# A change to a kernel

A Trainium2 kernel in raw Bass. Each change is traced through the code before it is run; then its result is given, and at the end why.

## The inputs

From the reference program:

~~~python
kernel_name = 'mk_gnn_preln_d4_gnn_r32_75b07d'
~~~

The reference program's inputs, by name, type and shape:

~~~text
x: float32 [3125, 256]
src: int32 [50000]
dst: int32 [50000]
edge_attr_3: float32 [50000, 3]
edge_attr_64: float32 [50000, 64]
edge_weight: float32 [50000]
L0_gnn_W: float32 [256, 256]
L0_gnn_a_l: float32 [1, 4, 64]
L0_gnn_a_r: float32 [1, 4, 64]
L1_gnn_W1: float32 [256, 256]
L1_gnn_b1: float32 [256]
L1_gnn_W2: float32 [256, 256]
L1_gnn_b2: float32 [256]
L2_gnn_W_edge: float32 [64, 256]
L2_gnn_W_rel: float32 [256, 256]
L2_gnn_b_rel: float32 [256]
L2_gnn_W_root: float32 [256, 256]
L2_gnn_gamma: float32 [256]
L2_gnn_beta: float32 [256]
L2_gnn_W_res: float32 [256, 256]
L3_gnn_W1e: float32 [3, 515, 256]
L3_gnn_b1e: float32 [3, 256]
L3_gnn_ge: float32 [3, 256]
L3_gnn_oe: float32 [3, 256]
L3_gnn_W2e: float32 [3, 256, 256]
L3_gnn_b2e: float32 [3, 256]
L3_gnn_W1n: float32 [3, 512, 256]
L3_gnn_b1n: float32 [3, 256]
L3_gnn_gn: float32 [3, 256]
L3_gnn_on: float32 [3, 256]
L3_gnn_W2n: float32 [3, 256, 256]
L3_gnn_b2n: float32 [3, 256]
~~~

## The kernel

This version passes the check below. Parts that the changes do not touch are left out, as marked.

~~~python
from contextlib import ExitStack
import concourse.bass as bass
# ... lines 3 to 8 stand in the diff
N, D, E = 3125, 256, 50000
P = 125
T = N // P
HEADS = 4
HD = D // HEADS
G = 2
RING = 4
CAP = G * 128
MOST = (E + T * (CAP - 1)) // CAP
UNITS = -(-MOST // RING) * RING
BLOCKS = UNITS * G
# ... lines 20 to 25 stand in the diff
BIG = 1e30
ALPHA = 0.2
EPS = 1e-5
S3 = 3
def turns(eng, total, ring, head, depth, step):
    assert head % ring == 0 and head >= depth
    end = total - total % ring
    for v in range(head):
        step(v, v % ring, lambda lag: v >= lag)
    with eng.Fori(head // ring, end // ring) as lap:
        for r in range(ring):
            step(lap * ring + r, r, lambda lag: True)
    for v in range(end, total + depth):
        step(v, v % ring, lambda lag: 0 <= v - lag < total)
def wait_past(eng, sem, value):
    if isinstance(value, int) and value <= 0:
        return
    eng.wait_ge(sem, value)
class Chain:
    def __init__(self, eng, sem):
        self.eng, self.sem, self.n = eng, sem, 0
    def link(self, ins):
        ins.then_inc(self.sem, 1)
        self.n = self.n + 1
        self.eng.wait_ge(self.sem, self.n)
    def at(self, n):
        self.n = n
    def loop(self, end, per, body):
        base = self.n
# ... lines 55 to 58 left out
def build(nc, x, src, dst, edge_attr_3, edge_attr_64, edge_weight, L0_gnn_W, L0_gnn_a_l, L0_gnn_a_r,
# ... lines 60 to 68 left out
    with ExitStack() as ctx:
        def sb(name, shape, dt=F32):
            return ctx.enter_context(nc.sbuf_tensor(name, shape, dt))
        def sem(name):
            return ctx.enter_context(nc.semaphore(name))
        X = sb("X", [P, T * D])
        KEEP = sb("KEEP", [P, T * D])
        Y = sb("Y", [P, T * D])
        ACC = sb("ACC", [P, T * AW])
        BT = sb("BT", [128, T * D])
        HL = sb("HL", [P, T * HEADS])
        MX = sb("MX", [P, T * HEADS])
        HM = sb("HM", [P, T * 2 * HEADS])
# ... lines 82 to 89 left out
        EPSC = sb("EPSC", [128, 1])
        DH = sb("DH", [128, BLOCKS * HW])
        SH = sb("SH", [128, BLOCKS * 2])
        DIDX = sb("DIDX", [128, BLOCKS], I32)
        SIDX = sb("SIDX", [128, BLOCKS], I32)
        DTILE = sb("DTILE", [1, UNITS], I32)
# ... lines 96 to 101 stand in the diff
        WA = sb("WA", [128, 2 * D])
        WB = sb("WB", [128, 2 * D])
        WC = sb("WC", [128, 2 * D])
        WD = sb("WD", [128, 2 * D])
        WF = sb("WF", [128, 2 * D])
        WE = sb("WE", [128, D])
        BIAS = sb("BIAS", [P, 8 * D])
        ALR = BIAS[:, 0:2 * D]
        gidx = sb("gidx", [128, RING * G], I32)
        gat = sb("gat", [128, RING, G, AW])
        oh = sb("oh", [128, RING, G, 128])
        ohw = sb("ohw", [128, 2, G, P])
        ohT = sb("ohT", [128, RING, G * 128])
        msg = sb("msg", [128, RING, G, AW])
        small = sb("small", [128, 64])
        wide = sb("wide", [P, 4, AW])
# ... lines 118 to 125 stand in the diff
        mask = Y[:, 4 * EC:5 * EC]
        prefix = Y[:, 5 * EC:6 * EC]
        ones_row = Y[:, 6 * EC:7 * EC]
        raw = {"dst": Y[:, 7 * EC:8 * EC].bitcast(I32), "src": Y[:, 8 * EC:9 * EC].bitcast(I32)}
# ... lines 130 to 148 left out
        base = sb("base", [P, T])
        tile_f = Y[0:1, 15 * EC:15 * EC + UNITS]
        inputs_in = sem("inputs_in")
        consts = sem("consts")
# ... lines 153 to 162 left out
        apart = sem("apart")
# ... lines 164 to 167 left out
        chain_b = sem("chain_b")
# ... lines 169 to 179 left out
        gidx_ready = sem("gidx_ready")
        landed = [sem(f"landed{r}") for r in range(RING)]
        oh_ready = sem("oh_ready")
        part_ready = sem("part_ready")
        acc_done = sem("acc_done")
        max_oh = sem("max_oh")
        max_neg = sem("max_neg")
        max_rows = sem("max_rows")
        max_done = sem("max_done")
        oh_turned = sem("oh_turned")
        ohT_ready = sem("ohT_ready")
# ... lines 191 to 193 left out
        msgs = sem("msgs")
        msg_relu = sem("msg_relu")
        msg_stats = sem("msg_stats")
        msg_sd = sem("msg_sd")
# ... lines 198 to 202 left out
        recip = sem("recip")
        ohw_ready = sem("ohw_ready")
# ... lines 205 to 210 left out
        ROWS = ["l0", "l0", "l1a", "l1b", "l2in", "l3in", "next0", "next1"]
        SCATTERS = ["deg", "l0", "l1a", "l1b", "l2", "e0", "e1", "e2"]
        GATHERS = ["max", "l0", "l1a", "l1b", "l2", "e0", "e1", "e2"]
        def laps(v, r, ring):
            return v // ring if isinstance(v, int) else (v - r) // ring
# ... lines 216 to 221 left out
        def tile(A, t, lo=0, hi=None, w=D):
# ... lines 223 to 225 left out
        def bias(k):
            return BIAS[:, k * D:(k + 1) * D]
        def hold(eng, s, value):
            wait_past(eng, s, value)
# ... lines 230 to 236 stand in the diff
        LAST = 2
        ROWS_TOTAL = [row_dmas(len(ROWS), r) for r in range(2)]
        block = ctx.enter_context(nc.Block())
# ... lines 240 to 262 left out
        def await_init(eng):
            eng.wait_ge(weights_in, 16 * len(INIT))
        def await_tables(eng, s):
# ... lines 266 to 271 stand in the diff
        @block.sync
        def _(sp):
            def load(out_, in_, s):
                sp.dma_start(out_, in_).then_inc(s, 16)
# ... lines 276 to 282 left out
            sp.wait_ge(blanked, 4)
# ... lines 284 to 288 left out
            def attrs(v, r, on):
                wait_past(sp, scattered[r], laps(v, r, 2) * 16 * CH)
# ... lines 291 to 294 left out
            for r in range(2):
                sp.wait_ge(scattered[r], EC // CH // 2 * 16 * CH)
            load(DH[:, :].rearrange("p (b c) -> p b c", c=HW),
                 by_dst.rearrange("(p b) c -> p b c", p=128)[:, :, 0:HW], lists_in["dst"])
            for r in range(2):
# ... lines 300 to 307 stand in the diff
            def unit_attrs(v, r, on):
                if not isinstance(v, int) or v >= RING:
                    sp.wait_ge(oh_turned, UNITS + v - RING + 1)
                sp.dma_start(attr_slot(r).rearrange("p (g c) -> p g c", g=G), by_dst.rearrange("(p b) c -> p b c", p=128)
                             [:, bass.ds(v * G, G), HW:REC]).then_inc(attrs_in[r], 16)
            sp.wait_ge(projected, T * (PHASES.index("l2in") + 1))
            turns(sp, UNITS, RING, RING, 0, unit_attrs)
# ... lines 315 to 328 stand in the diff
            sp.dma_start(out.rearrange("(t p) n -> p t n", p=P),
                         X[:, :].rearrange("p (t n) -> p t n", t=T)).then_inc(out_done, 16)
            sp.wait_ge(out_done, 16)
            for r in range(2):
                sp.wait_ge(rows_out[r], ROWS_TOTAL[r])
        @block.gpsimd
        def _(pool):
            pool.iota(IOTA[:, :], pattern=[[1, UNITS]], base=0, channel_multiplier=0,
                      allow_small_or_imprecise_dtypes=True).then_inc(consts, 1)
# ... lines 338 to 344 stand in the diff
                               pattern=[[1, 128]], channel_multiplier=-1).then_inc(consts, 1)
            def copies_done(n):
                pool.wait_ge(turn_ready, n)
                pool.sem_inc(apart, 1)
            pool.wait_ge(placed, 1)
            pool.wait_ge(blank_out, 16 * (BLOCKS // 22 + 1))
            def to_dst(v, r, on):
                if not isinstance(v, int) or v >= 2:
                    pool.wait_ge(scattered[r], laps(v, r, 2) * 16 * CH)
                pool.wait_ge(attr_landed[r], (laps(v, r, 2) + 1) * 16)
                pool.sem_inc(apart, 1)
                pool.tensor_copy(record[:, r, :, 0:HW], header[:, bass.ds(v * CH * HW, CH * HW)]
                                 .rearrange("p (j c) -> p j c", c=HW)).then_inc(turn_ready, 1)
# ... lines 358 to 381 left out
            def gather(name, table, width, index):
                q = GATHERS.index(name)
                used, before = USERS[name]
                if q:
                    last, n = USERS[GATHERS[q - 1]]
                    pool.wait_ge(last, n + UNITS)
# ... lines 388 to 397 stand in the diff
                            gat[:, r, g, AW - width:AW] if width == HEADS else gat[:, r, g, 0:width], None, table,
                            bass.IndirectOffsetOnAxis(ap=gidx[:, r * G + g:r * G + g + 1], axis=0)
                            ).then_inc(landed[r], 16)
                turns(pool, UNITS, RING, RING, 0, unit)
            pool.wait_ge(lists_ready["src"], 1)
            await_rows(pool, "l0")
# ... lines 404 to 410 left out
            for s in range(S3):
                await_rows(pool, "l3in" if s == 0 else f"next{s - 1}")
                gather(f"e{s}", rows, D, DIDX)
        @block.scalar
        def _(act):
            def roots(k):
                act.wait_ge(moments, k)
                act.activation(SD[:, :], MV[:, :].rearrange("p (t c) -> p t c", c=2)[:, :, 1], ACT.Sqrt,
                               bias=EPSC[0:P, :]).then_inc(rooted, 1)
            def project(name, A=KEEP, w=D, func=ACT.Copy, row_source=None):
                k = PHASES.index(name) * T
                km = MAKES.index(name) * T if name in MAKES else 0
                def step(t, r, on):
                    if on(0):
                        if name in MAKES:
                            act.wait_ge(made, km + t + 1)
                        hold(act, turned, k + t - 1)
                        act.activation(staged[:, r, :], tile(A, t, 0, D, w), func).then_inc(staged_in, 1)
                    if on(1):
                        o = (r + 1) % 2
                        act.wait_ge(turned, k + t)
                        wait_past(act, projected, k + t - 2)
                        act.activation(hT[:, o, :], psum[o][:, 0:2 * P], ACT.Copy).then_inc(turned_in, 1)
                    if row_source is not None and on(3):
                        act.wait_ge(drawn, k + t - 2)
                        row_source(t - 3, (r + 1) % 2)
                turns(act, T, 2, 4, 3, step)
            def rows_from(A, w=D):
                def go(t, r):
                    act.dma_start(rows[bass.ds(t * P, P), :], tile(A, t, 0, D, w)).then_inc(rows_out[r], 16)
                return go
            def rows_h_from(t, r):
                act.dma_start(rows_h[bass.ds(t * P, P), :], wide[:, r, :]).then_inc(rows_out[r], 16)
# ... lines 444 to 450 stand in the diff
                act.wait_ge(max_oh, v + 1)
                act.wait_ge(landed[r], (laps(v, r, RING) + 1) * 16 * G)
                wait_past(act, max_rows, v - 1)
                for h in range(HEADS):
                    for g in range(G):
                        ins = act.activation(cand[:, r % 2, h, g, :], oh[:, r, g, 0:P], ACT.Identity,
                                             bias=gat[:, r, g, D + h:D + h + 1])
                ins.then_inc(max_neg, 1)
            turns(act, UNITS, RING, RING, 0, candidates)
            def attend(v, r, on):
# ... lines 461 to 473 stand in the diff
            roots(2)
            project("l1a", func=ACT.Relu, row_source=rows_from(Y))
            project("l1b", row_source=rows_from(Y))
            roots(3)
            project("l2in", func=ACT.Relu, row_source=rows_from(KEEP))
            def attrs_in_sbuf(v, r, on):
                act.wait_ge(oh_turned, UNITS + v + 1)
                act.activation(ohT[:, r, 0:128], psum[r % 2][:, 0:128], ACT.Copy).then_inc(ohT_ready, 1)
            turns(act, UNITS, RING, RING, 0, attrs_in_sbuf)
            act.wait_ge(acc_done, UNITS * (SCATTERS.index("l2") + 1))
            project("l2out", ACC, AW)
            act.wait_ge(bn_sqsum, 2)
            act.activation(wide[:, 1, 0:D], wide[:, 1, 0:D], ACT.Sqrt, bias=EPSC[0:P, :]).then_inc(rooted, 1)
            roots(4)
            project("l3in", func=ACT.Relu, row_source=rows_staged)
            for s in range(S3):
                q = TURNS_BEFORE_E + s * UNITS
                def edge_net(v, r, on):
# ... lines 492 to 508 stand in the diff
                roots(5 + s)
                project(f"node{s}")
                if s < S3 - 1:
                    act.wait_ge(drawn, T * PHASES.index(f"next{s}"))
                    project(f"next{s}", ACC, AW, row_source=rows_staged)
        @block.vector
        def _(dve):
            ca, cb, cu = Chain(dve, chain_a), Chain(dve, chain_b), Chain(dve, chain_u)
            link = ca.link
            flat = msg[:, :, :, :].rearrange("p r g c -> p (r g c)")
            dve.memset(flat, 0.0).then_inc(blanked, 1)
            dve.memset(SH[:, :], 0.0).then_inc(blanked, 1)
            dve.wait_ge(blanked, 2)
# ... lines 522 to 528 stand in the diff
            link(dve.memset(ones_row, 1.0))
            link(dve.memset(header, 0.0))
            for name in ("dst", "src"):
                link(dve.tensor_copy(key_of[name], raw[name]))
# ... lines 533 to 590 left out
            def normalize(A, t):
                return dve.tensor_scalar(tile(KEEP, t), tile(A, t), mv(t, 0), RS[:, bass.ds(t, 1)],
                                         ALU.subtract, ALU.mult)
            def project(name, make, per_make, draw, per_draw, before=None):
                k = PHASES.index(name) * T
                a0, b0 = ca.n, cb.n
                def step(t, r, on):
                    if make is not None and on(0):
                        ca.at(a0 + t * per_make)
                        make(t).then_inc(made, 1)
                    if on(2):
                        dve.wait_ge(projected, k + t - 1)
                        if before is not None:
                            b, per = before
                            wait_past(dve, rows_out[r], row_dmas(b, r) + 16 * per * laps(t - 2, r, 2))
                        wait_past(dve, drawn, k + t - 2)
                        dve.sem_inc(apart, 1)
                        cb.at(b0 + (t - 2) * per_draw)
                        draw(t - 2, r).then_inc(drawn, 1)
                turns(dve, T, 2, 4, 2, step)
                ca.at(a0 + T * per_make if make is not None else a0)
                cb.at(b0 + T * per_draw)
            def product(r, j):
                return (psum[2 + r][0:P, (j % 2) * D:(j % 2 + 1) * D] if j < 2 else psum[4 + r][0:P, 0:D])
            ca.loop(T, 3, lambda t: stats(X, t))
            dve.sem_inc(moments, 1)
            rstd(1)
            await_init(dve)
            def draw_h(t, r):
# ... lines 620 to 623 left out
                dve.sem_inc(apart, 1)
                cb.link(dve.tensor_reduce(HL[:, bass.ds(t * HEADS, HEADS)],
                                          wide[:, 2, 0:D].rearrange("p (h f) -> p h f", h=HEADS), AX_X, ALU.add))
                cb.link(dve.tensor_tensor(wide[:, 2, 0:D], hrow, ALR[:, D:2 * D], ALU.mult))
# ... lines 628 to 633 stand in the diff
                for g in range(G):
                    col = (v * G + g) * hw
                    ins = dve.tensor_scalar(dest[:, r, g, 0:P], IOTA[:, 0:P], head_[:, bass.ds(col, 1)],
                                            None if scale is None else scale(v, g), ALU.is_equal,
                                            *([] if scale is None else [ALU.mult]))
                return ins
            def accumulate(q, v, r, table, width, A=ACC, aw=AW):
                dve.wait_ge(part_ready, q + v + 1)
                t = load_tile(table, v)
                wait_past(dve, acc_done, q + v)
                dve.tensor_tensor(A[:, bass.ds(t * aw, width)], psum[6 + r % 2][0:P, 0:width],
                                  A[:, bass.ds(t * aw, width)], ALU.add).then_inc(acc_done, 1)
# ... lines 646 to 661 left out
            def maxima(v, r, on):
                if on(0):
                    for g in range(G):
                        ins = dve.tensor_scalar(oh[:, r, g, 0:P], IOTA[:, 0:P], SH[:, bass.ds((v * G + g) * 2, 1)],
                                                -BIG, ALU.not_equal, ALU.mult)
                    ins.then_inc(max_oh, 1)
                if on(3):
                    dve.wait_ge(max_rows, v - 2)
                    wait_past(dve, max_done, v - 3)
                    for k in range(2):
                        ins = dve.tensor_reduce(
# ... lines 673 to 676 left out
                    dve.sem_inc(apart, 1)
                    t = load_tile(STILE, v - 3)
                    dve.tensor_tensor(MX[:, bass.ds(t * HEADS, HEADS)], wide[:, 3, D:AW],
                                      MX[:, bass.ds(t * HEADS, HEADS)], ALU.max).then_inc(max_done, 1)
# ... lines 681 to 683 left out
            hm = HM[:, :].rearrange("p (t c) -> p t c", c=2 * HEADS)
            hl = HL[:, :].rearrange("p (t h) -> p t h", h=HEADS)
            mx = MX[:, :].rearrange("p (t h) -> p t h", h=HEADS)
# ... lines 687 to 698 stand in the diff
                    for g in range(G):
                        ins = dve.tensor_tensor(
                            msg[:, o, g, 0:D].rearrange("p (h f) -> p h f", h=HEADS),
                            gat[:, o, g, 0:D].rearrange("p (h f) -> p h f", h=HEADS),
                            msg[:, o, g, D:AW].unsqueeze(2).broadcast_to([128, HEADS, HD]), ALU.mult)
                    ins.then_inc(msgs, 1)
                if on(2):
                    o = (r + 2) % RING
                    dve.wait_ge(mid_ready, v - 1)
                    dve.wait_ge(landed[o], (UNITS // RING + laps(v - 2, o, RING) + 1) * 16 * G)
                    cu.at(UNITS + (v - 2) * 3)
                    hs = psum[2 + r % 2][:, 0:G * 8].rearrange("p (g c) -> p g c", g=G)
                    e = small[:, o * 8:o * 8 + 8].rearrange("p (g h) -> p g h", g=G)
                    cu.link(dve.tensor_tensor(e, hs[:, :, 0:HEADS], gat[:, o, :, D:AW], ALU.add))
# ... lines 713 to 719 stand in the diff
            accs = ACC[:, :].rearrange("p (t c) -> p t c", c=AW)
            rden = RDEN[:, :].rearrange("p (t h) -> p t h", h=HEADS)
            link(dve.tensor_scalar(rden, accs[:, :, D:AW], 1e-16, None, ALU.add))
# ... lines 723 to 757 left out
            def convolved(t, b, relu):
                link_ = ca.link
# ... lines 760 to 784 left out
            def edge_messages(v, r, on):
                if on(2):
# ... lines 787 to 789 left out
                    for g in range(G):
                        ins = dve.tensor_tensor(msg[:, o, g, 0:D], psum[2 + 2 * (o % 2) + g][:, 0:D],
# ... lines 792 to 803 left out
            mean, scale = wide[:, 0, 0:D], wide[:, 1, 0:D]
            dve.wait_ge(bn_sum, 1)
            link(dve.tensor_scalar(mean, psum[6][0:P, 0:D], 1.0 / N, None, ALU.mult))
            def squares(t):
                ca.link(dve.tensor_tensor(tile(KEEP, t), tile(KEEP, t), mean, ALU.subtract))
                dve.tensor_tensor(tile(Y, t), tile(KEEP, t), tile(KEEP, t), ALU.mult).then_inc(bn_sq, 1)
# ... lines 810 to 812 left out
            dve.sem_inc(bn_sqsum, 1)
# ... lines 814 to 816 left out
            def add_bn(t):
                ca.link(dve.tensor_tensor(tile(KEEP, t), tile(KEEP, t), scale, ALU.mult))
                ca.link(dve.tensor_tensor(tile(KEEP, t), tile(KEEP, t), bias(6), ALU.add))
                ca.link(dve.tensor_tensor(tile(X, t), tile(X, t), tile(KEEP, t), ALU.add))
                stats(X, t)
# ... lines 822 to 845 stand in the diff
                        for g in range(G):
                            ins = dve.bn_stats(small[:, 16 + g * 6:22 + g * 6], msg[:, o, g, 0:D])
                        cu.at(cu0 + (v - 3))
                        cu.link(ins)
# ... lines 850 to 871 stand in the diff
                await_nets(dve, s)
                def summed(t):
                    link_ = ca.link
                    dve.sem_inc(apart, 1)
# ... lines 876 to 883 left out
                def draw_mix(t, r):
                    cb.link(dve.tensor_tensor(tile(KEEP, t), product(r, 0), tile(Y, t), ALU.add))
                    cb.link(dve.tensor_scalar(tile(KEEP, t), tile(KEEP, t), 0.0, None, ALU.max))
                    dve.sem_inc(apart, 1)
# ... lines 888 to 890 left out
                    dve.sem_inc(apart, 1)
                    return dve.tensor_copy(MV[:, bass.ds(t * 2, 2)], AG[:, :])
                project(f"mix{s}", None, 0, draw_mix, 4)
                dve.wait_ge(drawn, T * (PHASES.index(f"mix{s}") + 1))
                dve.sem_inc(moments, 1)
                rstd(7 + s)
                def normed(t):
                    dve.sem_inc(apart, 1)
# ... lines 899 to 903 left out
                def draw_last(t, r):
                    cb.link(dve.tensor_tensor(acc(t), product(r, 0), bias(7), ALU.add))
                    return dve.tensor_tensor(tile(X, t), acc(t), tile(X, t), ALU.add)
# ... lines 907 to 920 stand in the diff
                pe.matmul(psum[2][:, 0:T], ONES[0:P, :], count[:, :], start=True, stop=True)
                pe.matmul(psum[3][0:P, 0:T], LTRI[0:P, 0:P], count[:, :], start=True, stop=True).then_inc(prefixed, 1)
            def project(name, weights, extra=None):
                k = PHASES.index(name) * T
                def step(t, r, on):
                    if on(0):
                        pe.wait_ge(staged_in, k + t + 1)
                        wait_past(pe, turned_in, k + t - 1)
                        for c in range(2):
                            ins = pe.transpose(psum[r][:, c * P:(c + 1) * P], staged[:, r, c * 128:(c + 1) * 128],
                                               IDENT[0:P, 0:P])
                        ins.then_inc(turned, 1)
                    if on(1):
                        o = (r + 1) % 2
                        pe.wait_ge(turned_in, k + t)
                        wait_past(pe, drawn, k + t - 2)
                        for j, W in enumerate(weights):
                            place = psum[2 + o][0:P, j * D:(j + 1) * D] if j < 2 else psum[4 + o][0:P, 0:D]
                            for c in range(2):
                                ins = pe.matmul(place, hT[:, o, c * P:(c + 1) * P], Wc(W, c), start=(c == 0), stop=(c == 1))
                        ins.then_inc(projected, 1)
                    if extra is not None and on(3):
                        pe.wait_ge(drawn, k + t - 2)
                        extra(t - 3)
                turns(pe, T, 2, 4, 3 if extra else 1, step)
            await_init(pe)
            project("l0", [W0])
            def scatter(q, v, r, lhs, rhs, width, ready, value):
                pe.wait_ge(ready, value)
                wait_past(pe, acc_done, q + v - 1)
                for g in range(G):
                    ins = pe.matmul(psum[6 + r % 2][0:P, 0:width], lhs(g), rhs(g), start=(g == 0), stop=(g == G - 1))
                return ins.then_inc(part_ready, 1)
            def await_gather(name, v, r):
                pe.wait_ge(landed[r], (GATHERS.index(name) * (UNITS // RING) + laps(v, r, RING) + 1) * 16 * G)
# ... lines 956 to 960 left out
            def maxima(v, r, on):
                pe.wait_ge(max_neg, v + 1)
                wait_past(pe, max_done, v - 1)
                for h in range(HEADS):
                    for g in range(G):
                        ins = pe.transpose(
                            psum[2 + 2 * (r % 2) + h // 2][0:P, (h % 2) * 256 + g * 128:(h % 2) * 256 + g * 128 + 128],
# ... lines 968 to 978 stand in the diff
                    o = (r + 2) % RING
                    pe.wait_ge(ohT_ready, v - 1)
# ... lines 981 to 996 stand in the diff
                def unit(v, r, on):
                    await_gather(name, v, r)
                    scatter(q, v, r, lambda g: oh[:, r, g, 0:P], lambda g: gat[:, r, g, 0:D], D, oh_ready, q + v + 1)
# ... lines 1000 to 1004 left out
            def edge_messages(v, r, on):
                if on(0):
                    pe.wait_ge(attrs_in[r], (laps(v, r, RING) + 1) * 16)
                    wait_past(pe, ohT_ready, UNITS + v - 1)
                    pe.transpose(psum[r % 2][:, 0:128], attr_slot(r), IDENT[:, :]).then_inc(oh_turned, 1)
                if on(1):
                    o = (r + 3) % RING
                    pe.wait_ge(ohT_ready, UNITS + v)
                    wait_past(pe, msgs, UNITS + v - 2)
                    for g in range(G):
                        ins = pe.matmul(psum[2 + 2 * (o % 2) + g][:, 0:D], ohT[g * EA:(g + 1) * EA, o, 0:128],
# ... lines 1016 to 1023 left out
            def bn_sums(t):
                ins = pe.matmul(psum[6][0:P, 0:D], ONES[0:P, 0:P], tile(KEEP, t), start=isinstance(t, int) and t == 0,
                                stop=isinstance(t, int) and t == T - 1)
                if isinstance(t, int) and t == T - 1:
                    ins.then_inc(bn_sum, 1)
            project("l2out", [WF], bn_sums)
            def bn_squares(t, r, on):
                pe.wait_ge(bn_sq, t + 1)
                ins = pe.matmul(psum[7][0:P, 0:D], ONES[0:P, 0:P], tile(Y, t), start=isinstance(t, int) and t == 0,
                                stop=isinstance(t, int) and t == T - 1)
                if isinstance(t, int) and t == T - 1:
                    ins.then_inc(bn_sqsum, 1)
            turns(pe, T, 2, 2, 0, bn_squares)
            await_tables(pe, 0)
            project("l3in", [W0, WA, WB])
# ... lines 1039 to 1045 stand in the diff
                        pe.wait_ge(ohT_ready, qt + v - 1)
# ... lines 1047 to 1061 stand in the diff
                project(f"mix{s}", [WD])
                project(f"node{s}", [WF])
                if s < S3 - 1:
                    await_tables(pe, s + 1)
# ... lines 1066 to 1086 left out
~~~

## The check

Each version is built for the chip and then run in the instruction-level simulator with its race detector on. The run must end, and the outputs must be finite and agree with the reference within bounds. A version can fail by a data race, a semaphore race, a deadlock, NaN or inf, wrong values, a read of memory that it has not written, or a refusal by the build. The simulator fills memory that was never written with NaN and refuses most reads of bytes that still belong to an earlier tile.

## Change 1, to the kernel above

~~~diff
--- before.py
+++ after.py
@@ -3,6 +3,7 @@
 from concourse import mybir
 F32 = mybir.dt.float32
 I32 = mybir.dt.int32
+BF16 = mybir.dt.bfloat16
 ALU = mybir.AluOpType
 ACT = mybir.ActivationFunctionType
 AX_X = mybir.AxisListType.X
@@ -20,6 +21,7 @@
 EC = E // P
 HW = 8
 EA = 64
+AK = 96
 REC = HW + EA
 CH = 8
 AW = D + 4
@@ -96,6 +98,7 @@
         STILE = sb("STILE", [1, UNITS], I32)
         IOTA = sb("IOTA", [128, UNITS])
         IDENT = sb("IDENT", [128, 128])
+        IDENTB = sb("IDENTB", [128, 128], BF16)
         ONES = sb("ONES", [128, 128])
         LTRI = sb("LTRI", [128, 128])
         W0 = sb("W0", [128, 2 * D])
@@ -118,8 +121,20 @@
         staged = sb("staged", [P, 2, D])
         cand = msg[:, :, :, :].rearrange("p r g c -> p (r g c)")[:, 0:2 * HEADS * G * P].rearrange(
             "p (s h g n) -> p s h g n", s=2, h=HEADS, g=G)
+        ohb = oh[:, :, :, :].rearrange("p r g n -> p (r g n)").bitcast(BF16)[:, 0:RING * G * P].rearrange(
+            "p (r g n) -> p r g n", r=RING, g=G)
+        flatT = ohT[:, :, :].rearrange("p r n -> p (r n)").bitcast(BF16)
+        ohbT = flatT[:, 0:RING * G * 128].rearrange("p (r n) -> p r n", r=RING)
+        atT = flatT[0:AK, RING * G * 128:2 * RING * G * 128].rearrange("p (r n) -> p r n", r=RING)
+        free_b = SH[:, :].bitcast(BF16)
+        atb = free_b[:, 0:RING * G * AK].rearrange("p (r g n) -> p r g n", r=RING, g=G)
+        edge_w = free_b[0:AK, RING * G * AK:RING * G * AK + D]
+        BTB, KEEPB = BT[:, :].bitcast(BF16), KEEP[:, :].bitcast(BF16)
+        edge_in = WE[0:AK, :]
+        HMB = staged[:, :, :].rearrange("p s n -> p (s n)").bitcast(BF16)[:, 0:T * 6 * HEADS]
         hT = ohT[:, 0:2, 0:2 * P]
         psum = [ctx.enter_context(nc.psum_tensor(f"ps{k}", [128, 512], F32)) for k in range(8)]
+        psum_b = [psum[k][:, :].bitcast(BF16) for k in range(2)]
         key_of = {"dst": Y[:, 0:EC], "src": Y[:, EC:2 * EC]}
         bucket = Y[:, 2 * EC:3 * EC]
         rank = Y[:, 3 * EC:4 * EC]
@@ -230,7 +245,7 @@
             eng.sem_inc(apart, 1)
         def attr_slot(r):
             return ohT[:, r, 128:128 + G * EA]
-        USERS = {"max": (max_rows, 0), "l0": (msgs, 0), "l1a": (part_ready, 2 * UNITS),
+        USERS = {"max": (max_neg, 0), "l0": (msgs, 0), "l1a": (part_ready, 2 * UNITS),
                  "l1b": (part_ready, 3 * UNITS), "l2": (msgs, UNITS)}
         USERS.update({f"e{s}": (msgs, (2 + s) * UNITS) for s in range(S3)})
         TURNS_BEFORE_E = MSGS_BEFORE_E = 2 * UNITS
@@ -266,6 +281,8 @@
             eng.wait_ge(tables_in, 16 * len(table_loads(s)) * (s + 1))
         def await_nets(eng, s):
             eng.wait_ge(nets_in, 16 * len(net_loads(s)) * (s + 1))
+        edge_clear = sem("edge_clear")
+        edge_split = sem("edge_split")
         edge_rows_in = sem("edge_rows_in")
         tables_in = sem("tables_in")
         nets_in = sem("nets_in")
@@ -300,8 +317,11 @@
                 sp.wait_ge(pairs_out[r], EC // CH // 2 * 16 * CH)
             load(SH[:, :], by_src.rearrange("(p b) c -> p (b c)", p=128), lists_in["src"])
             sp.wait_ge(lists_ready["src"], 1)
-            load(BT[P:128, :].rearrange("p (t n) -> p t n", t=T),
-                 L3_gnn_W1e[0, 0:3, :].unsqueeze(1).broadcast_to([3, T, D]), edge_rows_in)
+            def load_edge_rows(s):
+                sp.wait_ge(edge_clear, s + 1)
+                for k in range(9):
+                    at = k // 3 * 32 + k % 3 * 3
+                    load(edge_in[at:at + 3, :], L3_gnn_W1e[s, 0:3, :], edge_rows_in)
             sp.wait_ge(projected, T * (PHASES.index("l1b") + 1))
             for a, b in table_loads(0):
                 load(a, b, tables_in)
@@ -315,14 +335,14 @@
             for s in range(S3):
                 if s == 0:
                     sp.wait_ge(finished, 1)
+                    load_edge_rows(0)
                 else:
                     sp.wait_ge(drawn, T * (PHASES.index(f"node{s - 1}") + 1))
                 for a, b in net_loads(s):
                     load(a, b, nets_in)
                 if s < S3 - 1:
                     sp.wait_ge(acc_done, UNITS * (SCATTERS.index(f"e{s}") + 1))
-                    load(BT[P:128, :].rearrange("p (t n) -> p t n", t=T),
-                         L3_gnn_W1e[s + 1, 0:3, :].unsqueeze(1).broadcast_to([3, T, D]), edge_rows_in)
+                    load_edge_rows(s + 1)
                     for a, b in table_loads(s + 1):
                         load(a, b, tables_in)
             sp.wait_ge(finished, LAST)
@@ -338,7 +358,10 @@
             pool.memset(ONES[:, :], 1.0).then_inc(consts, 1)
             pool.memset(IDENT[:, :], 0.0).then_inc(consts, 1)
             pool.memset(EPSC[:, :], EPS).then_inc(consts, 1)
-            pool.wait_ge(consts, 4)
+            pool.memset(IDENTB[:, :], 0.0).then_inc(consts, 1)
+            pool.wait_ge(consts, 5)
+            pool.affine_select(out=IDENTB[:, :], in_=IDENTB[:, :], compare_op=ALU.not_equal, fill=1.0, base=0,
+                               pattern=[[-1, 128]], channel_multiplier=1).then_inc(consts, 1)
             pool.affine_select(out=IDENT[:, :], in_=IDENT[:, :], compare_op=ALU.not_equal, fill=1.0, base=0,
                                pattern=[[-1, 128]], channel_multiplier=1).then_inc(consts, 1)
             pool.affine_select(out=LTRI[:, :], in_=ONES[:, :], compare_op=ALU.is_ge, fill=0.0, base=-1,
@@ -388,10 +411,13 @@
                 def unit(v, r, on):
                     if not isinstance(v, int) or v >= RING:
                         pool.wait_ge(used, before + v - RING + 1)
-                    pool.sem_inc(apart, 1)
-                    pool.tensor_copy(gidx[:, r * G:(r + 1) * G], index[:, bass.ds(v * G, G)]
-                                     ).then_inc(gidx_ready, 1)
-                    pool.wait_ge(gidx_ready, q * UNITS + v + 1)
+                    if r % 2 == 0:
+                        for k in range(2):
+                            wait_past(pool, landed[r + k], (q * (UNITS // RING) + laps(v, r, RING)) * 16 * G)
+                        pool.sem_inc(apart, 1)
+                        pool.tensor_copy(gidx[:, r * G:(r + 2) * G], index[:, bass.ds(v * G, 2 * G)]
+                                         ).then_inc(gidx_ready, 2)
+                        pool.wait_ge(gidx_ready, q * UNITS + v + 2)
                     pool.sem_inc(apart, 1)
                     for g in range(G):
                         pool.indirect_dma_start(
@@ -444,7 +470,7 @@
                 act.dma_start(rows_hr[bass.ds(t * P, P), :], wide[:, r, D:AW]).then_inc(rows_out[r], 16)
             def rows_staged(t, r):
                 act.dma_start(rows[bass.ds(t * P, P), :], wide[:, r, 0:D]).then_inc(rows_out[r], 16)
-            act.wait_ge(consts, 6)
+            act.wait_ge(consts, 8)
             roots(1)
             project("l0", func=ACT.Relu, row_source=rows_h_from)
             def candidates(v, r, on):
@@ -461,13 +487,17 @@
                 if on(1):
                     o = (r + 3) % RING
                     act.wait_ge(oh_turned, v)
-                    act.activation(ohT[0:P, o, :], psum[o % 2][0:P, 0:G * 128], ACT.Copy).then_inc(ohT_ready, 1)
+                    act.activation(ohbT[0:P, o, :], psum_b[o % 2][0:P, 0:G * 128], ACT.Copy).then_inc(ohT_ready, 1)
                 if on(2):
                     o = (r + 2) % RING
                     act.wait_ge(scores, v - 1)
                     act.activation(msg[:, o, :, D:AW], small[:, o * 8:o * 8 + 8].rearrange("p (g h) -> p g h", g=G),
                                    ACT.Exp).then_inc(probs, 1)
-            turns(act, UNITS, RING, 2 * RING, 2, attend)
+                if on(3):
+                    o = (r + 1) % RING
+                    wait_past(act, part_ready, UNITS + v - 4)
+                    act.activation(ohw[:, o % 2, :, :], ohb[:, o, :, :], ACT.Copy).then_inc(ohw_ready, 1)
+            turns(act, UNITS, RING, 2 * RING, 3, attend)
             act.wait_ge(hm_ready, 2)
             act.activation(DINV[:, :], CNT[:, :].rearrange("p (t c) -> p t c", c=2)[:, :, 0], ACT.Sqrt
                            ).then_inc(rooted, 1)
@@ -492,17 +522,26 @@
                     if on(1):
                         o = (r + 3) % RING
                         act.wait_ge(oh_turned, q + v)
-                        act.activation(ohT[:, o, :], psum[o % 2][:, 0:G * 128], ACT.Copy).then_inc(ohT_ready, 1)
+                        act.activation(ohbT[0:P, o, :], psum_b[o % 2][0:P, 0:G * 128], ACT.Copy)
+                        act.activation(atT[:, o, :], psum_b[o % 2][0:AK, G * 128:2 * G * 128], ACT.Copy
+                                       ).then_inc(ohT_ready, 1)
                     if on(3):
                         o = (r + 1) % RING
                         act.wait_ge(msg_stats, (s * UNITS + v - 2) * 2)
                         act.activation(small[:, o * 2:o * 2 + 2], msg[:, o, :, D + 1], ACT.Sqrt,
                                        bias=EPSC[:, :]).then_inc(msg_sd, 1)
+                    if on(4):
+                        act.wait_ge(recip, s * UNITS + v - 3)
+                        wait_past(act, part_ready, SCATTERS.index(f"e{s}") * UNITS + v - 5)
+                        for g in range(G):
+                            ins = act.activation(ohw[:, r % 2, g, :], ohb[:, r, g, :], ACT.Copy,
+                                                 scale=small[:, 8 + r * 2 + g:9 + r * 2 + g])
+                        ins.then_inc(ohw_ready, 1)
                     if on(2):
                         o = (r + 2) % RING
                         act.wait_ge(msgs, MSGS_BEFORE_E + s * UNITS + v - 1)
                         act.activation(msg[:, o, :, 0:D], msg[:, o, :, 0:D], ACT.Relu).then_inc(msg_relu, 1)
-                turns(act, UNITS, RING, 2 * RING, 3, edge_net)
+                turns(act, UNITS, RING, 2 * RING, 4, edge_net)
                 project(f"agg{s}")
                 act.wait_ge(drawn, T * PHASES.index(f"mix{s}"))
                 project(f"mix{s}", ACC, AW)
@@ -522,7 +561,7 @@
             dve.memset(flat[:, 0:22 * REC].rearrange("p (j c) -> p j c", c=REC)[:, :, 0], -1.0).then_inc(blanked, 1)
             dve.memset(SH[:, :].rearrange("p (j c) -> p j c", c=2)[:, :, 0], -1.0).then_inc(blanked, 1)
             dve.wait_ge(inputs_in, 16 * 5)
-            dve.wait_ge(consts, 6)
+            dve.wait_ge(consts, 8)
             head = header.rearrange("p (j c) -> p j c", c=HW)
             two_ = pair.rearrange("p (j c) -> p j c", c=2)
             link(dve.tensor_scalar(threshold[:, :], IOTA[:, 0:T], float(P), None, ALU.mult))
@@ -628,6 +667,11 @@
                 return dve.tensor_reduce(wide[:, r, D:AW], wide[:, 2, 0:D].rearrange("p (h f) -> p h f", h=HEADS),
                                          AX_X, ALU.add)
             project("l0", lambda t: normalize(X, t), 0, draw_h, 5, before=(0, 2))
+            def split(link_, A, parts, rest):
+                link_(dve.tensor_copy(parts[0], A))
+                link_(dve.tensor_tensor(rest, A, parts[0], ALU.subtract))
+                link_(dve.tensor_copy(parts[1], rest))
+                return dve.tensor_tensor(parts[2], rest, parts[1], ALU.subtract)
             def load_tile(table, v, most=T - 1):
                 return dve.value_load(table[0:1, bass.ds(v, 1)], min_val=0, max_val=most)
             def one_hot(dest, head_, hw, v, r, scale=None):
@@ -687,12 +731,17 @@
             link(dve.tensor_copy(hm[:, :, 0:HEADS], hl))
             link(dve.tensor_tensor(mx, mx, hl, ALU.add))
             link(dve.scalar_tensor_tensor(hm[:, :, HEADS:], mx, ALPHA, mx, ALU.mult, ALU.max))
+            parts = HMB.rearrange("p (k n) -> p k n", k=3)
+            link(split(link, HM[:, :], [parts[:, k, :] for k in range(3)], wide[:, 0, 0:T * 2 * HEADS]))
             dve.sem_inc(hm_ready, 1)
             def attention(v, r, on):
-                if on(4):
-                    accumulate(UNITS, v - 4, r, STILE, AW)
+                if on(5):
+                    accumulate(UNITS, v - 5, (r + 3) % RING, STILE, AW)
                 if on(0):
-                    one_hot(oh, SH, 2, v, r).then_inc(oh_ready, 1)
+                    if not isinstance(v, int) or v >= RING:
+                        dve.wait_ge(ohw_ready, v - RING + 1)
+                        dve.sem_inc(apart, 1)
+                    one_hot(ohb, SH, 2, v, r).then_inc(oh_ready, 1)
                 if on(3):
                     o = (r + 1) % RING
                     dve.wait_ge(probs, v - 2)
@@ -713,7 +762,7 @@
                     cu.link(dve.scalar_tensor_tensor(e, e, ALPHA, e, ALU.mult, ALU.max))
                     cu.link(dve.tensor_tensor(e, e, hs[:, :, HEADS:], ALU.subtract))
                     dve.tensor_scalar(e, e, 0.0, None, ALU.min).then_inc(scores, 1)
-            turns(dve, UNITS, RING, 2 * RING, 4, attention)
+            turns(dve, UNITS, RING, 2 * RING, 5, attention)
             dve.wait_ge(acc_done, 2 * UNITS)
             def acc(t, lo=0, hi=D):
                 return tile(ACC, t, lo, hi, AW)
@@ -822,24 +871,50 @@
             ca.loop(T, 6, add_bn)
             dve.sem_inc(finished, 1)
             dve.sem_inc(moments, 1)
+            heads = DH[:, :].rearrange("p (b c) -> p b c", c=HW)
+            a_f, r_f = (BT[:, k * 3 * BLOCKS:(k + 1) * 3 * BLOCKS].rearrange("p (b c) -> p b c", c=3)
+                        for k in range(2))
+            heads_b = DH[:, :].bitcast(BF16).rearrange("p (b c) -> p b c", c=2 * HW)
+            link(dve.tensor_copy(a_f, heads[:, :, 4:7]))
+            link(split(link, a_f, [heads_b[:, :, 6 + 3 * k:9 + 3 * k] for k in range(3)], r_f))
+            link(dve.memset(free_b[:, 0:RING * G * AK], 0.0))
+            link(dve.memset(edge_in, 0.0))
+            dve.sem_inc(edge_clear, 1)
+            def edge_weights(s):
+                dve.wait_ge(edge_rows_in, 16 * 9 * (s + 1))
+                rest = wide[0:AK, 2, 0:D]
+                link(dve.tensor_copy(edge_w, edge_in))
+                link(dve.tensor_tensor(rest, edge_in, edge_w, ALU.subtract))
+                link(dve.tensor_copy(edge_w[32:64, :], rest[32:64, :]))
+                link(dve.tensor_copy(edge_w[64:AK, :], rest[64:AK, :]))
+                link(dve.tensor_tensor(edge_w[64:AK, :], rest[64:AK, :], edge_w[64:AK, :], ALU.subtract))
+                dve.sem_inc(edge_split, 1)
+                if s < S3 - 1:
+                    dve.sem_inc(edge_clear, 1)
+            def own(t, k):
+                if k < 2:
+                    return BTB[0:P, bass.ds(t * 2 * D + k * D, D)]
+                return KEEPB[:, bass.ds(t * 2 * D, D)]
             def draw_tables(t, r):
                 cb.link(dve.tensor_copy(wide[:, r, 0:D], product(r, 0)))
-                cb.link(dve.tensor_tensor(BT[0:P, bass.ds(t * D, D)], product(r, 1), bias(0), ALU.add))
+                cb.link(dve.tensor_tensor(wide[:, 2, 0:D], product(r, 1), bias(0), ALU.add))
+                cb.link(split(cb.link, wide[:, 2, 0:D], [own(t, k) for k in range(3)], wide[:, 3, 0:D]))
                 return dve.tensor_tensor(tile(Y, t), product(r, 2), bias(1), ALU.add)
             rstd(6)
             await_tables(dve, 0)
-            project("l3in", lambda t: normalize(X, t), 0, draw_tables, 2, before=(ROWS.index("l3in"), 1))
+            project("l3in", lambda t: normalize(X, t), 0, draw_tables, 6, before=(ROWS.index("l3in"), 1))
             for s in range(S3):
                 q = SCATTERS.index(f"e{s}") * UNITS
                 m0 = MSGS_BEFORE_E + s * UNITS
                 clear()
+                edge_weights(s)
                 def edge_net(v, r, on):
-                    if on(0):
-                        dve.tensor_copy(oh[:, r, :, P:128], DH[:, bass.ds(v * G * HW, G * HW)]
-                                        .rearrange("p (g c) -> p g c", g=G)[:, :, 4:7])
-                        one_hot(oh, DH, HW, v, r).then_inc(oh_ready, 1)
                     if on(6):
                         accumulate(q, v - 6, (r + 2) % RING, DTILE, D + 2)
+                    if on(4):
+                        o = r
+                        dve.wait_ge(msg_sd, s * UNITS + v - 3)
+                        dve.reciprocal(small[:, 8 + o * 2:8 + o * 2 + 2], small[:, o * 2:o * 2 + 2]).then_inc(recip, 1)
                     if on(3):
                         o = (r + 1) % RING
                         dve.wait_ge(msg_relu, s * UNITS + v - 2)
@@ -850,22 +925,21 @@
                         dve.sem_inc(apart, 1)
                         for g in range(G):
                             dve.bn_aggr(msg[:, o, g, D:D + 2], small[:, 16 + g * 6:22 + g * 6]).then_inc(msg_stats, 1)
-                    if on(4):
-                        o = r
-                        dve.wait_ge(msg_sd, s * UNITS + v - 3)
-                        dve.reciprocal(small[:, 8 + o * 2:8 + o * 2 + 2], small[:, o * 2:o * 2 + 2]).then_inc(recip, 1)
-                        dve.wait_ge(recip, s * UNITS + v - 3)
-                        for g in range(G):
-                            col = ((v - 4) * G + g) * HW
-                            ins = dve.tensor_scalar(ohw[:, o % 2, g, :], IOTA[:, 0:P], DH[:, bass.ds(col, 1)],
-                                                    small[:, 8 + o * 2 + g:9 + o * 2 + g], ALU.is_equal, ALU.mult)
-                        ins.then_inc(ohw_ready, 1)
                     if on(2):
                         o = (r + 2) % RING
                         dve.wait_ge(mid_ready, 2 * UNITS + s * UNITS + v - 1)
                         dve.wait_ge(landed[o], (GATHERS.index(f"e{s}") * (UNITS // RING) + laps(v - 2, o, RING) + 1) * 16 * G)
                         dve.tensor_tensor(msg[:, o, :, 0:D], psum[2 + o % 2][:, :].rearrange("p (g f) -> p g f", g=G),
                                           gat[:, o, :, 0:D], ALU.add).then_inc(msgs, 1)
+                    if on(0):
+                        if not isinstance(v, int) or v >= RING:
+                            dve.wait_ge(ohw_ready, (s + 1) * UNITS + v - RING + 1)
+                        dve.sem_inc(apart, 1)
+                        dve.tensor_copy(
+                            atb[:, r, :, :].rearrange("p g (q c) -> p g q c", q=3)[:, :, :, 0:9],
+                            DH[:, bass.ds(v * G * HW, G * HW)].bitcast(BF16).rearrange("p (g c) -> p g c", g=G)
+                            [:, :, 6:15].unsqueeze(2).broadcast_to([128, G, 3, 9]))
+                        one_hot(ohb, DH, HW, v, r).then_inc(oh_ready, 1)
                 cu0 = UNITS * 4 + s * UNITS
                 turns(dve, UNITS, RING, 2 * RING, 6, edge_net)
                 dve.wait_ge(acc_done, q + UNITS)
@@ -907,14 +981,14 @@
                 if s < S3 - 1:
                     project(f"node{s}", normed, 2, draw_node, 0)
                     await_tables(dve, s + 1)
-                    project(f"next{s}", None, 0, draw_tables, 2, before=(ROWS.index(f"next{s}"), 1))
+                    project(f"next{s}", None, 0, draw_tables, 6, before=(ROWS.index(f"next{s}"), 1))
                 else:
                     project(f"node{s}", normed, 2, draw_last, 1)
             dve.wait_ge(drawn, T * len(PHASES))
             dve.sem_inc(finished, LAST - 1)
         @block.tensor
         def _(pe):
-            pe.wait_ge(consts, 6)
+            pe.wait_ge(consts, 8)
             for which in range(2):
                 pe.wait_ge(placed, which) if which else None
                 pe.wait_ge(counted, which + 1)
@@ -968,11 +1042,14 @@
                             cand[:, r % 2, h, g, :], IDENT[:, :])
                 ins.then_inc(max_rows, 1)
             turns(pe, UNITS, RING, RING, 0, maxima)
-            def turn_one_hot(qt, q, v, r, height):
+            def turn_one_hot(qt, q, v, r, attrs):
                 pe.wait_ge(oh_ready, q + v + 1)
                 wait_past(pe, ohT_ready, qt + v - 1)
                 for g in range(G):
-                    ins = pe.transpose(psum[r % 2][0:height, g * 128:(g + 1) * 128], oh[:, r, g, 0:height], IDENT[:, :])
+                    ins = pe.transpose(psum_b[r % 2][0:P, g * 128:(g + 1) * 128], ohb[:, r, g, :], IDENTB[:, :])
+                    if attrs:
+                        ins = pe.transpose(psum_b[r % 2][0:AK, (G + g) * 128:(G + g + 1) * 128], atb[:, r, g, :],
+                                           IDENTB[:, :])
                 ins.then_inc(oh_turned, 1)
             def attention(v, r, on):
                 if on(2):
@@ -981,16 +1058,17 @@
                     t = pe.value_load(STILE[0:1, bass.ds(v - 2, 1)], min_val=0, max_val=T - 1)
                     wait_past(pe, scores, v - 3)
                     for g in range(G):
-                        ins = pe.matmul(psum[2 + o % 2][:, g * 8:g * 8 + 8], ohT[0:P, o, g * 128:(g + 1) * 128],
-                                        HM[:, bass.ds(t * 2 * HEADS, 2 * HEADS)], start=True, stop=True)
+                        for k in range(3):
+                            ins = pe.matmul(psum[2 + o % 2][:, g * 8:g * 8 + 8], ohbT[0:P, o, g * 128:(g + 1) * 128],
+                                            HMB[:, bass.ds(k * T * 8 + t * 8, 8)], start=(k == 0), stop=(k == 2))
                     ins.then_inc(mid_ready, 1)
                 if on(1):
-                    turn_one_hot(0, UNITS, v - 1, (r + 3) % RING, P)
-                if on(3):
-                    o = (r + 1) % RING
-                    scatter(UNITS, v - 3, o, lambda g: oh[:, o, g, 0:P], lambda g: msg[:, o, g, :], AW, msgs, v - 2)
+                    turn_one_hot(0, UNITS, v - 1, (r + 3) % RING, False)
+                if on(4):
+                    pe.wait_ge(ohw_ready, v - 3)
+                    scatter(UNITS, v - 4, r, lambda g: ohw[:, r % 2, g, :], lambda g: msg[:, r, g, :], AW, msgs, v - 3)
             pe.wait_ge(hm_ready, 1)
-            turns(pe, UNITS, RING, 2 * RING, 3, attention)
+            turns(pe, UNITS, RING, 2 * RING, 4, attention)
             project("l1a", [WA])
             def weighted(name):
                 q = SCATTERS.index(name) * UNITS
@@ -1039,7 +1117,7 @@
             for s in range(S3):
                 q = SCATTERS.index(f"e{s}") * UNITS
                 qt = TURNS_BEFORE_E + s * UNITS
-                pe.wait_ge(edge_rows_in, 16 * (s + 1))
+                pe.wait_ge(edge_split, s + 1)
                 def edge_net(v, r, on):
                     if on(2):
                         o = (r + 2) % RING
@@ -1047,15 +1125,19 @@
                         t = pe.value_load(DTILE[0:1, bass.ds(v - 2, 1)], min_val=0, max_val=T - 1)
                         wait_past(pe, msgs, MSGS_BEFORE_E + s * UNITS + v - 3)
                         for g in range(G):
-                            ins = pe.matmul(psum[2 + o % 2][:, g * D:(g + 1) * D], ohT[:, o, g * 128:(g + 1) * 128],
-                                            BT[:, bass.ds(t * D, D)], start=True, stop=True)
+                            place = psum[2 + o % 2][:, g * D:(g + 1) * D]
+                            own_T = ohbT[0:P, o, g * 128:(g + 1) * 128]
+                            pe.matmul(place, own_T, BTB[0:P, bass.ds(t * 2 * D, D)], start=True, stop=False)
+                            pe.matmul(place, own_T, BTB[0:P, bass.ds(t * 2 * D + D, D)], start=False, stop=False)
+                            pe.matmul(place, own_T, KEEPB[:, bass.ds(t * 2 * D, D)], start=False, stop=False)
+                            ins = pe.matmul(place, atT[:, o, g * 128:(g + 1) * 128], edge_w, start=False, stop=True)
                         ins.then_inc(mid_ready, 1)
                     if on(1):
-                        turn_one_hot(qt, q, v - 1, (r + 3) % RING, 128)
+                        turn_one_hot(qt, q, v - 1, (r + 3) % RING, True)
                     if on(5):
                         o = (r + 3) % RING
                         scatter(q, v - 5, o, lambda g: ohw[:, o % 2, g, :], lambda g: msg[:, o, g, 0:D + 2], D + 2,
-                                ohw_ready, s * UNITS + v - 4)
+                                ohw_ready, (s + 1) * UNITS + v - 4)
                 turns(pe, UNITS, RING, 2 * RING, 5, edge_net)
                 await_nets(pe, s)
                 project(f"agg{s}", [WC])
~~~

### Trace

1. Hunks in diff order.
- BF16 and AK = 96 are added, with `IDENTB` [128,128] bf16.
- Views: `ohb` over oh; `ohbT` and `atT` over ohT; `atb` and `edge_w` over SH; `BTB`, `KEEPB`; `edge_in` over WE; `HMB` over staged; `psum_b` over banks 0 and 1.
- USERS "max" now names max_neg. edge_clear and edge_split are new; edge_rows_in now counts nine loads per layer.
- Pool: consts goes from 6 to 8, and gidx is copied two units at a time.
- ACT writes ohbT/atT and now makes ohw, in l0 and in the edge layers.
- DVE: `split`, HMB, deeper attention, head and weight splitting, six-link draw_tables, reordered edge_net.
- PE: bf16 transposes, three-part products, scatter from ohw at lag 4 in l0.

2. Sizes. MOST = (50000 + 25·255)//256 = 220, so UNITS = 220 and BLOCKS = 440.
- SH is 880 words, or 1760 bf16; atb takes 768 and edge_w ends at 1024.
- oh holds 2048 bf16; ohb takes 1000. ohT holds 2048; ohbT takes 0:1024 and atT 1024:2048.
- HMB takes 600 of staged's 1024.
- `psum_b` uses at most 512 of a bank's 1024 bf16. These fit; SBUF grows by 256 bytes.

3. consts: memsets of IOTA, ONES, IDENT, EPSC and IDENTB make 5, then three affine_selects make 8. ACT, DVE and PE all moved to 8, so every reader of IDENTB follows its write.

4. Gather. At r = 0 and 2, landed[r] and landed[r+1] are awaited at (q·55 + lap)·32, which is every DMA yet issued on those slots (two of 16 each). Old gidx columns are therefore free. The last copy is v = 218, columns 436:440. gidx_ready reaches q·220 + v + 2 after an increment of 2. The Trainium skill states compute increments as 1; whether the builder refuses a 2 is not shown. max_neg in place of max_rows: gat is read in this phase by the ACT `bias=gat[...]`, whose last instruction carries max_neg. That protects the bytes.

5. HMB shares staged. Does project("l1a") overwrite it early? ACT's `hold(act, turned, k + t - 1)` alone would not stop it, but `roots(2)` comes first. It needs moments 2, raised by DVE after `dve.wait_ge(acc_done, 2 * UNITS)`. Those sums follow part_ready, which follows all of PE's HMB matmuls. The split's temporary `wide[:, 0, ...]` was a row-DMA source in l0; the pool's await_rows(pool, "l0") precedes the max gather, and DVE reached this point only through maxima. Ordered.

6. Attention waits at middle step v.
- DVE on(5) needs part_ready for v-5, from PE step v-1. That needs ohw_ready for v-5 (ACT step v-2) and msgs for v-5 (DVE step v-2).
- DVE on(0) needs ohw_ready for v-4, from ACT step v-1, whose earlier waits are oh_turned for v-2 (oh_ready from DVE step v-2) and scores for v-3 (DVE step v-1).
- DVE on(2) needs mid_ready for v-2, from PE step v, which needs ACT step v-1.
All these edges point backwards or to PE step v, which itself waits only for earlier steps, so there is no cycle. First trips: v = 0..3 skip the ohw_ready wait, with oh free because maxima's last max_rows wait was 220. Last: ACT ends at v = 222, PE at 223, DVE at 224, covering unit 219.

7. ohw slots in l0. ACT for unit v-3 waits part_ready UNITS+v-4, meaning unit v-5 has been scattered; that is the same parity. PE's `ohw[:, r % 2]` for v-4 has matching parity. DVE accumulates unit v-5 from slot (r+3)%4, the bank used by its scatter. The msg slot of v-2 is rewritten after on(5) saw v-5, so v-6 has been read.

8. bf16 transposes. Input and output are both bf16, as the Trainium skill's PSUM page requires of transposes. The same page warns that 2-byte transposes write word pairs; runs are 128 wide and start at multiples of 128, so every pair is aligned. Odd ohb starts such as 125 are still multiples of 2 bytes.

9. DH heads. Words 4:7 go to a_f in BT before bf16 places 6:15 (words 3 to 7) are overwritten. Word 0, used by one_hot, stays. Whether words 3 or 7 are needed later rests on omitted lines, but the printed edge layers use only column 0 and 6:15. The atb copy reads nine values, repeated to q·32 + 0..8.

10. Edge weights. Loads land at rows 0,3,6,32,35,38,64,67,70: three copies of W for each group. edge_w becomes first, second and third parts in the three groups, giving (a0+a1+a2)(w0+w1+w2). Other rows and columns were zeroed by memset. DVE operand pairs start together at partitions 32 and 64.
Counts: SP waits edge_clear s+1; DVE waits 144(s+1); PE waits edge_split s+1. edge_clear 2 and 3 follow the linked reads of edge_in, so reload is ordered. SP's wait for edge_clear 1 cannot block DVE, whose tables were loaded earlier.

11. KEEP's reuse. own(t, 2) writes tile t in step t+2, after `projected` for t, hence after ACT staged it. In next{s}, A is ACC, so KEEP is idle. It is rewritten by summed only after the edge acc_done. The summed lines are omitted; no printed line needs old KEEP. draw_tables links: copy, add, three inside split, one outside, making 6, as stated.

12. Edge waits at step v.
- DVE on(4) needs msg_sd for v-4, ACT step v-1.
- DVE on(3) needs msg_relu for v-3, at the end of ACT step v-1, which itself needs recip v-5 and msgs v-3 from DVE step v-1.
- DVE on(0), now last, needs ohw_ready for v-4 from ACT step v; that step wants msg_stats v-3 and recip v-4, both issued earlier in DVE step v, and oh_turned v-1 from PE step v, fed by DVE step v-1.
Had on(0) stayed first this would lock; the move prevents it. Tail: recip of unit 219 at v = 223 overwrites unit 215's, whose ohw was awaited at v = 219.

13. The removed `dve.wait_ge(recip...)` guarded a DVE read that is gone; ACT now waits recip s·220+v-3. ohw_ready offsets (s+1)·220 include l0's 220. ACT's part_ready 1100+v-5 at s = 0 covers unit v-6.

14. Legality left: `DH[:, bass.ds(v * G * HW, G * HW)].bitcast(BF16)` on a dynamic slice must double its offset, and `ACT.Copy` takes a pointer scale. The skill allows pointer scales on ACTIVATE; the offset doubling is not shown.

15. Weighing: no cycle, unordered access or wrong count emerged. The riskiest new access is rewriting ohb/atb while ACT and PE read them, closed by `dve.wait_ge(ohw_ready, (s + 1) * UNITS + v - RING + 1)`. The version is expected to pass, with residual risk in the dynamic bitcast and the increment of 2.

Verdict before the run: it passes the check (chance of passing: 75 in 100).

### Result

The version passed the check.

## Why change 1 passed

A near version failed with a data race:

~~~text
RaceCondition: Single-core race (core 0)
READ(wide) without proper synchronization with prior op WRITE(wide) which is DVE instruction #7802, but this READ is only synchronized with DVE instructions through #7799.
Prior Instruction I-7599 : DVE TensorTensor wait:S[chain_b]>=203 out=[dt.float32@wide_set+520:[[1040, 125], [1, 256]]] in=[dt.float32@ps3_set+256:[[512, 125], [1, 256]], dt.float32@BIAS_set:[[2048, 125], [1, 256]]] op=AluOpType.add  update:S[chain_b]++1
Current Instruction I-7601 : DVE TensorCopy wait:S[chain_b]>=204 out=[dt.bfloat16@BT_set+512:[[12800, 125], [1, 256]]] in=[dt.float32@wide_set+520:[[1040, 125], [1, 256]]]  update:S[chain_b]++1
~~~

From that version to this one:

~~~diff
--- before.py
+++ after.py
@@ -903,5 +903,5 @@
             rstd(6)
             await_tables(dve, 0)
-            project("l3in", lambda t: normalize(X, t), 0, draw_tables, 2, before=(ROWS.index("l3in"), 1))
+            project("l3in", lambda t: normalize(X, t), 0, draw_tables, 6, before=(ROWS.index("l3in"), 1))
             for s in range(S3):
                 q = SCATTERS.index(f"e{s}") * UNITS
@@ -982,5 +982,5 @@
                     project(f"node{s}", normed, 2, draw_node, 0)
                     await_tables(dve, s + 1)
-                    project(f"next{s}", None, 0, draw_tables, 2, before=(ROWS.index(f"next{s}"), 1))
+                    project(f"next{s}", None, 0, draw_tables, 6, before=(ROWS.index(f"next{s}"), 1))
                 else:
                     project(f"node{s}", normed, 2, draw_last, 1)
~~~

`draw_tables` now makes six chained operations per tile: the copy, the add, three links inside `split`, and `cb.link(split(...))` itself. `project` restarts the count with `cb.at(b0 + (t - 2) * per_draw)`, so `per_draw` must equal 6, and both calls pass 6.

The near version passes 2. Its message shows the effect. The copy writes `BT_set+512`, which is `t * 2 * D` with t = 1, so this is the second tile. The add waits for 203, which is b0 + 2 + 1, giving b0 = 200. Tile 0 had already raised `chain_b` to 206, so the waits for 203 and 204 are met by tile 0's increments. The TensorCopy then reads `wide` at 520 with nothing ordering it after I-7599; the message says it is synchronized only through #7799, while the write is #7802.

With 6, tile 1 waits for 207 and 208, which only its own copy and add supply. The count rule comes from the code. That a VectorE read after a VectorE write needs such a wait is stated by the Trainium skill's VectorE page: its DRAIN does not make a same-engine read-after-write safe. No chip run is shown.

The trace in hindsight. The forecast was right. Step 11 decided it, with six links recounted against `per_draw`, though step 15 named another access as riskiest. One slip: step 3 says "memsets of IOTA, ONES, IDENT, EPSC and IDENTB make 5", but IOTA is written by `pool.iota`, so there are four memsets and one iota; the total of 5 stands. The pass settles the open doubts of steps 4 and 14: the build takes an increment of 2 and the bitcast of a dynamic slice. Steps 5, 9 and 11 leaned partly on left-out lines, such as where moments reaches 2 and who else uses KEEP.

To carry over. When a helper adds chained operations to a loop body whose semaphore count is restarted from a per-trip constant, recount the links, those inside the helper included, and compare with that constant at every call.
